# Moving the last chunks of the kernel-matrix split to GpSimd, and reshuffling the summed, halved and cast slots of the DLRM tower

A Trainium2 kernel in raw Bass, reviewed for correctness before it was run.

## The reference

~~~python
import numpy as np
import jax
import jax.numpy as jnp
def _softmax(x, axis=-1):
    return jax.nn.softmax(x, axis=axis)
def _gelu(x):
    return jax.nn.gelu(x, approximate=True)
def _silu(x):
    return jax.nn.silu(x)
def _sigmoid(x):
    return jax.nn.sigmoid(x)
def _layernorm(x, axis=-1, eps=1e-05):
    m = jnp.mean(x, axis=axis, keepdims=True)
    v = jnp.var(x, axis=axis, keepdims=True)
    return (x - m) / jnp.sqrt(v + eps)
def _scatter_add(tgt, idx, src, axis=0):
    return tgt.at[idx].add(src)
def _segment_sum(src, seg, n):
    return jax.ops.segment_sum(src, seg, n)
kernel_name = 'mk_dlrm_tower_d1_rec_r8_17b2c2'
def setup_inputs(seed: int=0):
    np.random.seed(seed)
    _w = jnp.asarray
    def _rec_inputs():
        import jax
        import jax.numpy as jnp
        _tk = jax.random.key(seed)
        dense_ctx = jax.random.normal(jax.random.fold_in(_tk, 190), (2048, 16), jnp.float32)
        ids = jnp.stack([jax.random.randint(jax.random.fold_in(_tk, 200 + f), (2048,), 0, v, jnp.int32) for f, v in enumerate([1000, 125000, 12500, 1250, 12500, 125000, 1000, 12500, 125000, 1000, 1000, 1250, 12500, 12500, 1250, 1000, 1250, 12500, 1250, 12500, 1000, 1000, 1000, 12500, 1250, 1250, 1250, 1000, 1250, 1000, 1000, 1000])], axis=1)
        tbl_0 = 0.05 * jax.random.normal(jax.random.fold_in(_tk, 500 + 0), (1000, 64), jnp.float32)
        tbl_1 = 0.05 * jax.random.normal(jax.random.fold_in(_tk, 500 + 1), (125000, 64), jnp.float32)
        tbl_2 = 0.05 * jax.random.normal(jax.random.fold_in(_tk, 500 + 2), (12500, 64), jnp.float32)
        tbl_3 = 0.05 * jax.random.normal(jax.random.fold_in(_tk, 500 + 3), (1250, 64), jnp.float32)
        tbl_4 = 0.05 * jax.random.normal(jax.random.fold_in(_tk, 500 + 4), (12500, 64), jnp.float32)
        tbl_5 = 0.05 * jax.random.normal(jax.random.fold_in(_tk, 500 + 5), (125000, 64), jnp.float32)
        tbl_6 = 0.05 * jax.random.normal(jax.random.fold_in(_tk, 500 + 6), (1000, 64), jnp.float32)
        tbl_7 = 0.05 * jax.random.normal(jax.random.fold_in(_tk, 500 + 7), (12500, 64), jnp.float32)
        tbl_8 = 0.05 * jax.random.normal(jax.random.fold_in(_tk, 500 + 8), (125000, 64), jnp.float32)
        tbl_9 = 0.05 * jax.random.normal(jax.random.fold_in(_tk, 500 + 9), (1000, 64), jnp.float32)
        tbl_10 = 0.05 * jax.random.normal(jax.random.fold_in(_tk, 500 + 10), (1000, 64), jnp.float32)
        tbl_11 = 0.05 * jax.random.normal(jax.random.fold_in(_tk, 500 + 11), (1250, 64), jnp.float32)
        tbl_12 = 0.05 * jax.random.normal(jax.random.fold_in(_tk, 500 + 12), (12500, 64), jnp.float32)
        tbl_13 = 0.05 * jax.random.normal(jax.random.fold_in(_tk, 500 + 13), (12500, 64), jnp.float32)
        tbl_14 = 0.05 * jax.random.normal(jax.random.fold_in(_tk, 500 + 14), (1250, 64), jnp.float32)
        tbl_15 = 0.05 * jax.random.normal(jax.random.fold_in(_tk, 500 + 15), (1000, 64), jnp.float32)
        tbl_16 = 0.05 * jax.random.normal(jax.random.fold_in(_tk, 500 + 16), (1250, 64), jnp.float32)
        tbl_17 = 0.05 * jax.random.normal(jax.random.fold_in(_tk, 500 + 17), (12500, 64), jnp.float32)
        tbl_18 = 0.05 * jax.random.normal(jax.random.fold_in(_tk, 500 + 18), (1250, 64), jnp.float32)
        tbl_19 = 0.05 * jax.random.normal(jax.random.fold_in(_tk, 500 + 19), (12500, 64), jnp.float32)
        tbl_20 = 0.05 * jax.random.normal(jax.random.fold_in(_tk, 500 + 20), (1000, 64), jnp.float32)
        tbl_21 = 0.05 * jax.random.normal(jax.random.fold_in(_tk, 500 + 21), (1000, 64), jnp.float32)
        tbl_22 = 0.05 * jax.random.normal(jax.random.fold_in(_tk, 500 + 22), (1000, 64), jnp.float32)
        tbl_23 = 0.05 * jax.random.normal(jax.random.fold_in(_tk, 500 + 23), (12500, 64), jnp.float32)
        tbl_24 = 0.05 * jax.random.normal(jax.random.fold_in(_tk, 500 + 24), (1250, 64), jnp.float32)
        tbl_25 = 0.05 * jax.random.normal(jax.random.fold_in(_tk, 500 + 25), (1250, 64), jnp.float32)
        tbl_26 = 0.05 * jax.random.normal(jax.random.fold_in(_tk, 500 + 26), (1250, 64), jnp.float32)
        tbl_27 = 0.05 * jax.random.normal(jax.random.fold_in(_tk, 500 + 27), (1000, 64), jnp.float32)
        tbl_28 = 0.05 * jax.random.normal(jax.random.fold_in(_tk, 500 + 28), (1250, 64), jnp.float32)
        tbl_29 = 0.05 * jax.random.normal(jax.random.fold_in(_tk, 500 + 29), (1000, 64), jnp.float32)
        tbl_30 = 0.05 * jax.random.normal(jax.random.fold_in(_tk, 500 + 30), (1000, 64), jnp.float32)
        tbl_31 = 0.05 * jax.random.normal(jax.random.fold_in(_tk, 500 + 31), (1000, 64), jnp.float32)
        _rk = jax.random.fold_in(_tk, 7)
        W_top1 = 0.0441942 * jax.random.normal(jax.random.fold_in(_tk, 801), (512, 512), jnp.float32)
        W_top2 = 0.0441942 * jax.random.normal(jax.random.fold_in(_tk, 802), (512, 256), jnp.float32)
        W_top3 = 0.0625 * jax.random.normal(jax.random.fold_in(_tk, 803), (256, 1), jnp.float32)
        b_top1 = jnp.zeros((512,), jnp.float32)
        b_top2 = jnp.zeros((256,), jnp.float32)
        return (dense_ctx, ids, tbl_0, tbl_1, tbl_2, tbl_3, tbl_4, tbl_5, tbl_6, tbl_7, tbl_8, tbl_9, tbl_10, tbl_11, tbl_12, tbl_13, tbl_14, tbl_15, tbl_16, tbl_17, tbl_18, tbl_19, tbl_20, tbl_21, tbl_22, tbl_23, tbl_24, tbl_25, tbl_26, tbl_27, tbl_28, tbl_29, tbl_30, tbl_31, W_top1, b_top1, W_top2, b_top2, W_top3)
    dense_ctx, ids, tbl_0, tbl_1, tbl_2, tbl_3, tbl_4, tbl_5, tbl_6, tbl_7, tbl_8, tbl_9, tbl_10, tbl_11, tbl_12, tbl_13, tbl_14, tbl_15, tbl_16, tbl_17, tbl_18, tbl_19, tbl_20, tbl_21, tbl_22, tbl_23, tbl_24, tbl_25, tbl_26, tbl_27, tbl_28, tbl_29, tbl_30, tbl_31, W_top1, b_top1, W_top2, b_top2, W_top3 = _rec_inputs()
    def _L0_rec_setup():
        import jax, jax.numpy as jnp
        import numpy as np
        B = 256
        NUM_FIELDS = 32
        EMBED = 64
        P = NUM_FIELDS * (NUM_FIELDS - 1) // 2
        _ROW, _COL = np.triu_indices(NUM_FIELDS, k=1)
        ROW_IDX = jnp.asarray(_ROW, dtype=jnp.int32)
        COL_IDX = jnp.asarray(_COL, dtype=jnp.int32)
        key = jax.random.key(seed)
        k1, k2 = jax.random.split(key)
        emb_inputs = jax.random.normal(k1, (B, NUM_FIELDS, EMBED), dtype=jnp.float32)
        fan_in = P * EMBED
        fan_out = EMBED
        std = float(np.sqrt(2.0 / (fan_in + fan_out)))
        kernel = jax.random.normal(k2, (EMBED, P, EMBED), dtype=jnp.float32) * std
        return {'emb_inputs': emb_inputs, 'kernel': kernel}
    _L0_rec_all = _L0_rec_setup()
    _L0_rec_in = {k: v for k, v in _L0_rec_all.items() if k in ('kernel',)}
    del _L0_rec_all
    return {'dense_ctx': dense_ctx, 'ids': ids, 'tbl_0': tbl_0, 'tbl_1': tbl_1, 'tbl_2': tbl_2, 'tbl_3': tbl_3, 'tbl_4': tbl_4, 'tbl_5': tbl_5, 'tbl_6': tbl_6, 'tbl_7': tbl_7, 'tbl_8': tbl_8, 'tbl_9': tbl_9, 'tbl_10': tbl_10, 'tbl_11': tbl_11, 'tbl_12': tbl_12, 'tbl_13': tbl_13, 'tbl_14': tbl_14, 'tbl_15': tbl_15, 'tbl_16': tbl_16, 'tbl_17': tbl_17, 'tbl_18': tbl_18, 'tbl_19': tbl_19, 'tbl_20': tbl_20, 'tbl_21': tbl_21, 'tbl_22': tbl_22, 'tbl_23': tbl_23, 'tbl_24': tbl_24, 'tbl_25': tbl_25, 'tbl_26': tbl_26, 'tbl_27': tbl_27, 'tbl_28': tbl_28, 'tbl_29': tbl_29, 'tbl_30': tbl_30, 'tbl_31': tbl_31, 'W_top1': W_top1, 'b_top1': b_top1, 'W_top2': W_top2, 'b_top2': b_top2, 'W_top3': W_top3, 'L0_rec_kernel': _L0_rec_in['kernel']}
def reference(dense_ctx, ids, tbl_0, tbl_1, tbl_2, tbl_3, tbl_4, tbl_5, tbl_6, tbl_7, tbl_8, tbl_9, tbl_10, tbl_11, tbl_12, tbl_13, tbl_14, tbl_15, tbl_16, tbl_17, tbl_18, tbl_19, tbl_20, tbl_21, tbl_22, tbl_23, tbl_24, tbl_25, tbl_26, tbl_27, tbl_28, tbl_29, tbl_30, tbl_31, W_top1, b_top1, W_top2, b_top2, W_top3, L0_rec_kernel):
    import jax
    import jax.numpy as jnp
    def _L0_rec_ref(emb_inputs, kernel):
        import jax, jax.numpy as jnp
        import numpy as np
        B = 256
        NUM_FIELDS = 32
        EMBED = 64
        P = NUM_FIELDS * (NUM_FIELDS - 1) // 2
        _ROW, _COL = np.triu_indices(NUM_FIELDS, k=1)
        ROW_IDX = jnp.asarray(_ROW, dtype=jnp.int32)
        COL_IDX = jnp.asarray(_COL, dtype=jnp.int32)
        p = emb_inputs[:, ROW_IDX]
        q = emb_inputs[:, COL_IDX]
        return jnp.einsum('bne,hne,bnh->bn', p, kernel, q)
    e = jnp.stack([tbl_0[ids[:, 0]], tbl_1[ids[:, 1]], tbl_2[ids[:, 2]], tbl_3[ids[:, 3]], tbl_4[ids[:, 4]], tbl_5[ids[:, 5]], tbl_6[ids[:, 6]], tbl_7[ids[:, 7]], tbl_8[ids[:, 8]], tbl_9[ids[:, 9]], tbl_10[ids[:, 10]], tbl_11[ids[:, 11]], tbl_12[ids[:, 12]], tbl_13[ids[:, 13]], tbl_14[ids[:, 14]], tbl_15[ids[:, 15]], tbl_16[ids[:, 16]], tbl_17[ids[:, 17]], tbl_18[ids[:, 18]], tbl_19[ids[:, 19]], tbl_20[ids[:, 20]], tbl_21[ids[:, 21]], tbl_22[ids[:, 22]], tbl_23[ids[:, 23]], tbl_24[ids[:, 24]], tbl_25[ids[:, 25]], tbl_26[ids[:, 26]], tbl_27[ids[:, 27]], tbl_28[ids[:, 28]], tbl_29[ids[:, 29]], tbl_30[ids[:, 30]], tbl_31[ids[:, 31]]], axis=1)
    z = _L0_rec_ref(e, L0_rec_kernel)
    z = z.reshape(z.shape[0], -1)
    h = jnp.concatenate([z, dense_ctx], axis=1)
    h = jnp.maximum(h @ W_top1 + b_top1, 0.0)
    h = jnp.maximum(h @ W_top2 + b_top2, 0.0)
    y = h @ W_top3
    return y
_drawn_inputs = setup_inputs
def setup_inputs(seed=0):
    import zlib
    import numpy as np
    out = dict(_drawn_inputs(seed))
    spreads = {'b_top1': (0.0, 0.1), 'b_top2': (0.0, 0.1)}
    factors = {'tbl_0': 8.0,
     'tbl_1': 8.0,
     'tbl_2': 8.0,
     'tbl_3': 8.0,
     'tbl_4': 8.0,
     'tbl_5': 8.0,
     'tbl_6': 8.0,
     'tbl_7': 8.0,
     'tbl_8': 8.0,
     'tbl_9': 8.0,
     'tbl_10': 8.0,
     'tbl_11': 8.0,
     'tbl_12': 8.0,
     'tbl_13': 8.0,
     'tbl_14': 8.0,
     'tbl_15': 8.0,
     'tbl_16': 8.0,
     'tbl_17': 8.0,
     'tbl_18': 8.0,
     'tbl_19': 8.0,
     'tbl_20': 8.0,
     'tbl_21': 8.0,
     'tbl_22': 8.0,
     'tbl_23': 8.0,
     'tbl_24': 8.0,
     'tbl_25': 8.0,
     'tbl_26': 8.0,
     'tbl_27': 8.0,
     'tbl_28': 8.0,
     'tbl_29': 8.0,
     'tbl_30': 8.0,
     'tbl_31': 8.0,
     'L0_rec_kernel': 8.0}
    for name, (base, spread) in spreads.items():
        noise = np.random.default_rng([zlib.crc32(name.encode()), seed]).standard_normal(out[name].shape)
        drawn = base * np.exp(spread * noise) if base else spread * noise
        out[name] = jnp.asarray(drawn.astype(out[name].dtype))
    for name, factor in factors.items():
        out[name] = (out[name] * factor).astype(out[name].dtype)
    return out
~~~

## The kernel before

This version passed the check below.

~~~python
from contextlib import ExitStack
import concourse.bass as bass
from concourse import mybir
ALU = mybir.AluOpType
ACT = mybir.ActivationFunctionType
AX_X = mybir.AxisListType.X
F32 = mybir.dt.float32
F32R = mybir.dt.float32r
I32 = mybir.dt.int32
U32 = mybir.dt.uint32
P = 128
BANK = 512
QF = 4
SLOT = 16
QUAD_LEADS = (1, 1, 1, 1, 1, 1, 1, 1)
MLP_LEADS = (1, 1, 1, 1, 1, 1, 1, 1, 1)
LOW_AFTER = (1, 2, 3, 5)
WITHIN_AT = {7: 0, 18: 2, 26: 4, 31: 6, 32: 6}
T_RING = 3
SHARED_RING = 3
SUMMED_RING = 2
ACT_PAIRS = 8
K_LEAD, K_STEP = 10, 2
K_AHEAD = 3
MLP_SLOTS = ((0, 5), (0, 10), (0, 16), (0, 22), (0, 29), (1, 5), (1, 10), (1, 16), (1, 22))
GATHER_FROM, GATHER_STEP = 0.5, 0.85
FOLD = 8
KRING = 5
def plan(fields):
    quads = fields // QF
    kinds = [(i, j) for i in range(quads) for j in range(i + 1, quads)]
    for s, i in WITHIN_AT.items():
        kinds.insert(s, (i, None))
    slots, n = [], 0
    for i, j in kinds:
        if j is None:
            quad = [QF * i, QF * i + QF]
            crossing = [(q + a, q + b) for q in quad for a in (0, 1) for b in (2, 3)]
            beside = [(q + a, q + a + 1) for q in quad for a in (0, 2)]
            last = [s for s, x in WITHIN_AT.items() if x == i]
            pairs = crossing + beside if len(last) == 1 else crossing if len(slots) == last[0] else beside
        else:
            pairs = [(QF * i + a, QF * j + b) for a in range(QF) for b in range(QF)]
        slots.append((n, pairs, i, j))
        n += len(pairs)
    assert n == fields * (fields - 1) // 2 and len(slots) % T_RING == 0
    return slots
def runs(pairs):
    out = []
    for m, (i, _) in enumerate(pairs):
        if out and out[-1][0] == i:
            out[-1][2] += 1
        else:
            out.append([i, m, 1])
    return out
def dlrm_tower(nc, dense, ids, tables, W1, b1, W2, b2, W3, KT, out):
    B, DC = dense.shape
    NF = len(tables)
    D = tables[0].shape[1]
    H1, H2 = W2.shape
    TILES = B // P
    BODIES = TILES // 2
    NP = NF * (NF - 1) // 2
    QUADS = NF // QF
    KC = W1.shape[0] // P
    M1, M2 = H1 // P, H2 // P
    PB = 2 * P
    SLOTS = plan(NF)
    NS = len(SLOTS)
    assert NP + DC == KC * P and M1 == KC and D == P // 2 and TILES % 2 == 0
    uses = [[s for s, (_, pairs, _, _) in enumerate(SLOTS) if any(i // QF == q for i, _ in pairs)] for q in range(QUADS)]
    first_use, last_use = [min(x) for x in uses], [max(x) for x in uses]
    ERING = 4
    TR_AT = {1: (0, 2), 3: (0, 3), 8: (0, 4), 14: (0, 5), 20: (0, 6), 24: (0, 7), 27: (1, 0), 31: (1, 1)}
    CAST_AT = {3: (0, 4), 8: (0, 5), 14: (0, 6), 18: (0, 7), 21: (1, 0), 24: (1, 1), 28: (1, 2), 31: (1, 3)}
    START_CAST_AT = {0: 2, 2: 3}
    for s, (ahead, q) in TR_AT.items():
        before = q + QUADS * ahead - ERING
        assert before < 0 or s >= last_use[before]
        assert s < first_use[q] + NS * ahead
    GATHERS_AT = {}
    for q in range(QUADS):
        at = min(s for s, (_, _, i, j) in enumerate(SLOTS) if q in ((i, i + 1) if j is None else (j,)))
        GATHERS_AT.setdefault(at, []).append(q)
    WHOLE = [4, 12, 20]
    HALVED = [0, 8, 16, 24, 28, 30]
    SUMMED = sorted(WHOLE + HALVED)
    SHARED = [s for s in range(NS) if s not in SUMMED]
    assert all(len(SLOTS[s][1]) == SLOT for s in SUMMED)
    assert 2 * len(SUMMED) % SUMMED_RING == 0 and 2 * len(SHARED) % SHARED_RING == 0
    STEPS = D // FOLD
    def place(u, s):
        if s in SHARED:
            return (len(SHARED) * u + SHARED.index(s)) % SHARED_RING
        return SHARED_RING + (len(SUMMED) * u + SUMMED.index(s)) % SUMMED_RING
    def by_slot(items):
        at = {}
        for s, *item in items:
            at.setdefault(s % NS, []).append((s // NS, *item))
        return at
    SUM_AT = by_slot([(k + 3, k) for k in SUMMED])
    FOLD_AT = by_slot([(k + 4, k) for k in SUMMED])
    REDUCE_AT = by_slot([(k + 1 + (k + 1 in SUMMED), k) for k in SHARED])
    PAST = 1 + max(s for at in (SUM_AT, FOLD_AT, REDUCE_AT) for s in at if any(x[0] for x in at[s]))
    MLP = [("z", 1)] + [("layer1", m) for m in range(M1)] + [("layer2", m) for m in range(M2)] + [("layer3", 0), ("z", 0)]
    BATCHES = len(MLP)
    MLP_AT = {at: batch for batch, at in enumerate(MLP_SLOTS)}
    assert len(MLP_AT) == BATCHES and not any(s in TR_AT or s in SUM_AT for _, s in MLP_AT)
    QUAD_EVAC_AT = {(s - lead) % NS: (x[0] - (s < lead), x[1]) for (s, x), lead in zip(TR_AT.items(), QUAD_LEADS)}
    MLP_EVAC_AT = {(u, s - lead): batch for ((u, s), batch), lead in zip(MLP_AT.items(), MLP_LEADS)}
    def quads_before(s):
        return sum(x <= s for x in TR_AT)
    def batches_before(u, s):
        return sum(at < (u, s) for at in MLP_AT)
    ctx = ExitStack()
    with ctx:
        def sb(name, shape, dt):
            return ctx.enter_context(nc.sbuf_tensor(name, shape, dt))
        def sem(name):
            return ctx.enter_context(nc.semaphore(name))
        kst = sb("kst", [P, NP * D], F32R)
        E = sb("E", [P, 2, NF, D], F32)
        nat = sb("nat", [P, 2, QF, 2, D], F32R)
        eA = sb("eA", [P, ERING, QF, P], F32R)
        eB = sb("eB", [P, ERING, QF, P], F32R)
        prod = sb("prod", [P, SHARED_RING + SUMMED_RING, SLOT * D], F32)
        z = sb("z", [P, 2, KC * P], F32)
        mlp = sb("mlp", [P, (KC + M1 + M2) * PB + KC * H1 + M1 * H2], F32)
        mlp_at = 0
        def part(blocks, width):
            nonlocal mlp_at
            mlp_at += blocks * width
            return mlp[:, mlp_at - blocks * width:mlp_at].rearrange("p (k c) -> p k c", k=blocks)
        zT, h1T, h2T, w1, w2 = part(KC, PB), part(M1, PB), part(M2, PB), part(KC, H1), part(M1, H2)
        raw = [mlp[0:D, r * SLOT * D:(r + 1) * SLOT * D] for r in range(KRING)]
        w3 = sb("w3", [P, M2], F32)
        b1c = sb("b1c", [P, M1], F32)
        b2c = sb("b2c", [P, M2], F32)
        identr = sb("identr", [P, P], F32R)
        ident = identr[:, :].bitcast(F32)
        ident_start = z[:, 0, 0:P]
        idx = sb("idx", [P, 2, NF], I32)
        y = sb("y", [1, PB], F32)
        T = ctx.enter_context(nc.psum_tensor("T", [P, T_RING, SLOT * D], F32))
        psE = psM = ctx.enter_context(nc.psum_tensor("psE", [P, BANK], F32))
        psZ = ctx.enter_context(nc.psum_tensor("psZ", [P, SLOT, FOLD], F32))
        idx_in = [sem(f"idx_in{u}") for u in range(2)]
        gathered = [[sem(f"gathered{u}_{q}") for q in range(QUADS)] for u in range(2)]
        dense_in = [sem(f"dense_in{u}") for u in range(2)]
        weights_in = sem("weights_in")
        k_in = [sem(f"k_in{r}") for r in range(KRING)]
        kh_done = sem("kh_done")
        k_done = sem("k_done")
        ident_0 = sem("ident_0")
        ident_1 = sem("ident_1")
        identr_done = sem("identr_done")
        cast_done = sem("cast_done")
        low_done = sem("low_done")
        e_transposed = sem("e_transposed")
        a_done = sem("a_done")
        b_done = [sem(f"b_done{r}") for r in range(ERING)]
        t_ready = sem("t_ready")
        mult_done = sem("mult_done")
        dve_reduced = sem("dve_reduced")
        act_reduced = sem("act_reduced")
        summed = sem("summed")
        folded = sem("folded")
        halved = sem("halved")
        mlp_pe = sem("mlp_pe")
        mlp_act = sem("mlp_act")
        y_out = sem("y_out")
        def share(size):
            return size - ACT_PAIRS * size // SLOT
        def k_cols(s):
            return slice(SLOTS[s][0] * D, (SLOTS[s][0] + len(SLOTS[s][1])) * D)
        def k_before(s, lead):
            upto = [min(NS, lead + K_STEP * x) for x in (s - 1, s)]
            return range(upto[0] if s else 0, upto[1])
        def bodies(eng, body):
            body(0, True, False)
            with eng.Fori(1, BODIES - 1) as b:
                body(b, False, False)
            body(BODIES - 1, False, True)
        def ordinal(b, batch):
            return (b - 1) * BATCHES + 1 + batch
        END = ordinal(BODIES, 0)
        def free_bank(i):
            return T[:, i // 2, i % 2 * BANK:(i % 2 + 1) * BANK]
        def z_read(b, u):
            return ordinal(b, BATCHES - 1) + 1 if u == 0 else ordinal(b + 1, 0) + 1
        block = ctx.enter_context(nc.Block())
        @block.sync
        def _(sp):
            def load_k(c):
                if c >= KRING:
                    sp.wait_ge(k_done, c - KRING + 1)
                sp.dma_start(raw[c % KRING][:, 0:len(SLOTS[c][1]) * D], KT[:, k_cols(c)]).then_inc(k_in[c % KRING], 16)
            def load_idx(t, u):
                sp.dma_start(idx[:, u, :], ids[bass.ts(t, P), :]).then_inc(idx_in[u], 16)
            def load_dense(t, u):
                sp.dma_start(z[:, u, NP:NP + DC], dense[bass.ts(t, P), :]).then_inc(dense_in[u], 16)
            def swap_halves(Q, r):
                sp.wait_ge(a_done, Q + 1)
                sp.dma_start(eB[0:D, r].bitcast(F32), eA[D:P, r].bitcast(F32)).then_inc(b_done[r], 16)
                sp.dma_start(eB[D:P, r].bitcast(F32), eA[0:D, r].bitcast(F32)).then_inc(b_done[r], 16)
            def store_y(b, more=0):
                sp.wait_ge(mlp_act, ordinal(b, BATCHES - 2) + 1 + more)
                sp.dma_start(out[:, bass.ts(b - 1, PB)], y[:, :]).then_inc(y_out, 16)
            load_idx(0, 0)
            for c in range(KRING):
                load_k(c)
            load_idx(1, 1)
            for c in range(KRING, K_LEAD):
                load_k(c)
            swap_halves(0, 0)
            def body(b, first, last):
                for u in range(2):
                    t = 2 * b + u
                    for s in range(NS):
                        if first and u == 0:
                            for c in k_before(s, K_LEAD + KRING):
                                if c >= K_LEAD:
                                    load_k(c)
                            if s == 0:
                                swap_halves(1, 1)
                            if s == 2:
                                load_dense(0, 0)
                                load_dense(1, 1)
                            if s == 13:
                                sp.wait_ge(k_done, NS)
                                sp.dma_start(w1[:, :, :], W1.rearrange("(k p) m -> p k m", p=P)).then_inc(weights_in, 16)
                                sp.dma_start(w2[:, :, :], W2.rearrange("(k p) m -> p k m", p=P)).then_inc(weights_in, 16)
                                sp.dma_start(w3[:, :], W3).then_inc(weights_in, 16)
                                sp.dma_start(b1c[:, :], b1).then_inc(weights_in, 16)
                                sp.dma_start(b2c[:, :], b2).then_inc(weights_in, 16)
                        if s == (12, 30)[u] and not (first and u == 0) and not (last and u == 1):
                            sp.wait_ge(mlp_pe, z_read(b - 1 + u, 1 - u))
                            load_dense(t + 1, 1 - u)
                        if s == 26 and not last:
                            sp.wait_ge(mult_done, NS * t + max(GATHERS_AT) + 1)
                            load_idx(t + 2, u)
                        if s in TR_AT:
                            ahead, q = TR_AT[s]
                            if not (last and u == 1 and ahead):
                                swap_halves(QUADS * (t + ahead) + q, q % ERING)
                        if u == 1 and s == 26 and not first:
                            store_y(b)
            bodies(sp, body)
            store_y(BODIES, 1)
            sp.wait_ge(y_out, 16 * BODIES)
        @block.gpsimd
        def _(pool):
            def gather(u, start, end):
                for f in range(start, end):
                    nc.gpsimd.indirect_dma_start(
                        out=E[:, u, f, :], out_offset=None, in_=tables[f],
                        in_offset=bass.IndirectOffsetOnAxis(ap=idx[:, u, f:f + 1].bitcast(U32), axis=0),
                    ).then_inc(gathered[u][f // QF], 16)
            def low(Q, u, q):
                pool.wait_ge(cast_done, Q + 1)
                nc.gpsimd.tensor_tensor(nat[:, q % 2, :, 1, :], E[:, u, QF * q:QF * q + QF, :],
                                        nat[:, q % 2, :, 0, :].bitcast(F32), ALU.subtract).then_inc(low_done, 1)
            nc.gpsimd.memset(ident_start, 0.0).then_inc(ident_0, 1)
            pool.wait_ge(idx_in[0], 16)
            gather(0, 0, QF)
            pool.wait_ge(ident_0, 1)
            nc.gpsimd.affine_select(out=ident_start, in_=ident_start, compare_op=ALU.not_equal, fill=1.0,
                                    base=0, pattern=[[-1, P]], channel_multiplier=1).then_inc(ident_1, 1)
            for q in range(1, QUADS):
                gather(0, QF * q, QF * q + QF)
                if q in LOW_AFTER:
                    Q = LOW_AFTER.index(q)
                    low(Q, 0, Q)
            def halve(t, u, s):
                pool.wait_ge(mult_done, NS * t + s + 1)
                x = prod[:, place(u, s), :].rearrange("p (n h) -> p n h", h=D)
                nc.gpsimd.tensor_tensor(x[:, :, 0:D // 2], x[:, :, 0:D // 2], x[:, :, D // 2:D], ALU.add).then_inc(halved, 1)
            ORDER = [(k + 1, "halve", k) for k in HALVED] + [(0, "low", (0, 3))]
            ORDER += [(at + 1, "low", which) for at, which in CAST_AT.items() if at + 1 < 28]
            ORDER += [(GATHER_FROM + GATHER_STEP * f, "gather", f) for f in range(NF)]
            ORDER.sort(key=lambda x: x[0])
            def body(b, first, last):
                for u in range(2):
                    t = 2 * b + u
                    more = not (last and u == 1)
                    if not (first and u == 0):
                        low(QUADS * t + 2, u, 2)
                    if more:
                        pool.wait_ge(idx_in[1 - u], 16 * (b + 1 + u))
                        if not (first and u == 0):
                            pool.wait_ge(mult_done, NS * t)
                    for _, what, x in ORDER:
                        if what == "low" and (more or not x[0]) and not (first and u == 0 and x == (0, 3)):
                            low(QUADS * (t + x[0]) + x[1], u ^ x[0], x[1])
                        if what == "gather" and more:
                            gather(1 - u, x, x + 1)
                        if what == "halve" and not (first and u == 0):
                            halve(t, u, x)
            bodies(pool, body)
        @block.scalar
        def _(act):
            def cast_k(cs):
                for c in cs:
                    act.wait_ge(k_in[c % KRING], 16 * (c // KRING + 1))
                    nc.scalar.activation(kst[0:D, k_cols(c)], raw[c % KRING][:, 0:len(SLOTS[c][1]) * D],
                                         ACT.Copy).then_inc(kh_done, 1)
            def cast(Q, b, u, q, start=False):
                act.wait_ge(gathered[u][q], 16 * QF * (b + 1))
                if not start:
                    act.wait_ge(e_transposed, Q - 1)
                nc.scalar.activation(nat[:, q % 2, :, 0, :], E[:, u, QF * q:QF * q + QF, :],
                                     ACT.Copy).then_inc(cast_done, 1)
            def evacuate_quad(Q, q):
                act.wait_ge(e_transposed, Q + 1)
                fields = min(QF, NF - 1 - QF * q)
                nc.scalar.activation(eA[:, q % ERING, 0:fields, :],
                                     psE[:, 0:fields * P].rearrange("p (f b) -> p f b", b=P),
                                     ACT.Copy).then_inc(a_done, 1)
            def mlp_evacuate(b, batch):
                act.wait_ge(mlp_pe, ordinal(b, batch) + 1)
                what, m = MLP[batch]
                if what == "z":
                    last = nc.scalar.activation(zT[:, :, m * P:(m + 1) * P], psM[:, :].rearrange("p (k b) -> p k b", k=KC), ACT.Copy)
                elif what == "layer1":
                    last = nc.scalar.activation(h1T[:, m, :], psM[:, 0:PB], ACT.Relu, bias=b1c[:, m:m + 1])
                elif what == "layer2":
                    last = nc.scalar.activation(h2T[:, m, :], psM[:, 0:PB], ACT.Relu, bias=b2c[:, m:m + 1])
                else:
                    last = nc.scalar.activation(y[:, :], psM[0:1, 0:PB], ACT.Copy)
                last.then_inc(mlp_act, 1)
            def reduce(t, u, s):
                n, size = SLOTS[s][0], len(SLOTS[s][1])
                act.wait_ge(mult_done, NS * t + s + 1)
                for m in range(share(size), size):
                    x = prod[:, place(u, s), m * D:(m + 1) * D]
                    last = nc.scalar.activation(x, x, ACT.Copy, accum_out=z[:, u, n + m:n + m + 1])
                last.then_inc(act_reduced, 1)
            cast_k(range(0, 5))
            cast(0, 0, 0, 0, start=True)
            cast_k(range(5, 8))
            evacuate_quad(0, 0)
            cast_k(range(8, 9))
            cast(1, 0, 0, 1, start=True)
            def body(b, first, last):
                for u in range(2):
                    t = 2 * b + u
                    more = not (last and u == 1)
                    for s in range(NS):
                        if first and u == 0:
                            cast_k(c for c in k_before(s, K_LEAD + K_AHEAD) if c >= 9)
                            if s == 0:
                                evacuate_quad(1, 1)
                            if s in START_CAST_AT:
                                cast(START_CAST_AT[s], 0, 0, START_CAST_AT[s])
                        if s in QUAD_EVAC_AT:
                            ahead, q = QUAD_EVAC_AT[s]
                            if more or not ahead:
                                evacuate_quad(QUADS * (t + ahead) + q, q)
                        if s in CAST_AT:
                            ahead, q = CAST_AT[s]
                            if more or not ahead:
                                bb, uu = (b, u) if not ahead else (b, 1) if u == 0 else (b + 1, 0)
                                cast(QUADS * (t + ahead) + q, bb, uu, q)
                        batch = MLP_EVAC_AT.get((u, s))
                        if first and batch == BATCHES - 1:
                            act.wait_ge(weights_in, 5 * 16)
                        if batch is not None and (batch == BATCHES - 1 or not first):
                            mlp_evacuate(b, batch)
                        if u == 1 and s == 31 and not first:
                            act.wait_ge(y_out, 16 * b)
                        if s == 0 and not (first):
                            act.wait_ge(mlp_pe, z_read(b - 1, u))
                        if s in SHARED:
                            reduce(t, u, s)
            bodies(act, body)
            act.wait_ge(mlp_pe, END + 2)
            nc.scalar.activation(zT[:, :, P:PB], free_bank(0).rearrange("p (k b) -> p k b", k=KC), ACT.Copy).then_inc(mlp_act, 1)
            for m in range(M1):
                last = nc.scalar.activation(h1T[:, m, 0:P], psM[:, m * P:(m + 1) * P], ACT.Relu, bias=b1c[:, m:m + 1])
            last.then_inc(mlp_act, 1)
            for m in range(M1):
                act.wait_ge(mlp_pe, END + 3 + m)
                nc.scalar.activation(h1T[:, m, P:PB], free_bank(1 + m)[:, 0:P], ACT.Relu, bias=b1c[:, m:m + 1]).then_inc(mlp_act, 1)
            for m in range(M2):
                act.wait_ge(mlp_pe, END + 3 + M1 + m)
                nc.scalar.activation(h2T[:, m, :], free_bank((5 + m) % 6)[:, 0:PB], ACT.Relu, bias=b2c[:, m:m + 1]).then_inc(mlp_act, 1)
            act.wait_ge(mlp_pe, END + 3 + M1 + M2)
            nc.scalar.activation(y[:, :], free_bank(1)[0:1, 0:PB], ACT.Copy).then_inc(mlp_act, 1)
        @block.vector
        def _(dve):
            def low_k(c):
                dve.wait_ge(kh_done, c + 1)
                nc.vector.tensor_tensor(kst[D:P, k_cols(c)], raw[c % KRING][:, 0:len(SLOTS[c][1]) * D],
                                        kst[0:D, k_cols(c)].bitcast(F32), ALU.subtract).then_inc(k_done, 1)
            def multiply(b, t, u, s, first):
                _, pairs, i, j = SLOTS[s]
                for q in GATHERS_AT.get(s, []):
                    dve.wait_ge(gathered[u][q], 16 * QF * (b + 1))
                dve.wait_ge(t_ready, NS * t + s + 1)
                early = first and u == 0
                if s in SUMMED:
                    k = SUMMED.index(s)
                    if not (early and k < SUMMED_RING):
                        dve.wait_ge(summed, len(SUMMED) * t + k - SUMMED_RING + 1)
                else:
                    k = SHARED.index(s)
                    if not (early and k < SHARED_RING):
                        before = len(SHARED) * t + k - SHARED_RING + 1
                        dve.wait_ge(act_reduced, before)
                        dve.wait_ge(dve_reduced, before)
                p, t_slot = prod[:, place(u, s), :], T[:, s % T_RING, :]
                if j is not None:
                    last = nc.vector.tensor_tensor(
                        p.rearrange("p (i x) -> p i x", i=QF), t_slot.rearrange("p (i x) -> p i x", i=QF),
                        E[:, u, QF * j:QF * j + QF, :].rearrange("p f h -> p (f h)").unsqueeze(1).broadcast_to([P, QF, QF * D]),
                        ALU.mult)
                else:
                    two = E[:, u, QF * i:QF * i + 2 * QF, :]
                    x = 0
                    if len(pairs) >= SLOT // 2:
                        x = 8 * D
                        last = nc.vector.tensor_tensor(
                            p[:, 0:x].rearrange("p (q i x) -> p q i x", q=2, i=2), t_slot[:, 0:x].rearrange("p (q i x) -> p q i x", q=2, i=2),
                            two.rearrange("p (q f) h -> p q (f h)", q=2)[:, :, 2 * D:4 * D].unsqueeze(2).broadcast_to([P, 2, 2, 2 * D]),
                            ALU.mult)
                    if len(pairs) != SLOT // 2:
                        y = x + QF * D
                        last = nc.vector.tensor_tensor(
                            p[:, x:y].rearrange("p (k h) -> p k h", k=QF), t_slot[:, x:y].rearrange("p (k h) -> p k h", k=QF),
                            two.rearrange("p (k a) h -> p k a h", a=2)[:, :, 1, :], ALU.mult)
                last.then_inc(mult_done, 1)
            def reduce(t, u, s):
                n, size = SLOTS[s][0], len(SLOTS[s][1])
                k = share(size)
                dve.wait_ge(mult_done, NS * t + s + 1)
                nc.vector.tensor_reduce(z[:, u, n:n + k], prod[:, place(u, s), 0:k * D].rearrange("p (n h) -> p n h", h=D),
                                        AX_X, ALU.add).then_inc(dve_reduced, 1)
            def fold(t, u, s):
                n, size = SLOTS[s][0], len(SLOTS[s][1])
                k = SUMMED.index(s)
                dve.wait_ge(summed, len(SUMMED) * t + k + 1)
                nc.vector.tensor_reduce(z[:, u, n:n + size], psZ[:, :, :],
                                        AX_X, ALU.add).then_inc(folded, 1)
            def after_slot(t, u, s, first, past=False):
                for back, k in FOLD_AT.get(s, []):
                    if not (first and back) and not (past and not back):
                        fold(t - back, u ^ back, k)
                for back, k in REDUCE_AT.get(s, []):
                    if not (first and back) and not (past and not back):
                        reduce(t - back, u ^ back, k)
            for c in range(3):
                low_k(c)
            dve.wait_ge(ident_1, 1)
            nc.vector.tensor_copy(identr[:, :], ident_start).then_inc(identr_done, 1)
            def body(b, first, last):
                for u in range(2):
                    t = 2 * b + u
                    for s in range(NS):
                        if first and u == 0:
                            for c in k_before(s, K_LEAD):
                                if c >= 3:
                                    low_k(c)
                        multiply(b, t, u, s, first)
                        if s == 1 and not first:
                            dve.wait_ge(mlp_pe, z_read(b - 1, u))
                        after_slot(t, u, s, first and u == 0)
            bodies(dve, body)
            for s in range(PAST):
                after_slot(TILES, 0, s, False, past=True)
        @block.tensor
        def _(pe):
            def transpose_quad(Q, q, batches=None):
                pe.wait_ge(low_done, Q + 1)
                if not (isinstance(Q, int) and Q == 0):
                    pe.wait_ge(a_done, Q)
                if batches is not None:
                    pe.wait_ge(mlp_act, batches)
                for f in range(min(QF, NF - 1 - QF * q)):
                    last = nc.tensor.transpose(psE[:, f * P:(f + 1) * P].bitcast(F32R),
                                               nat[:, q % 2, f, :, :].rearrange("p a h -> p (a h)"), identr[:, :])
                last.then_inc(e_transposed, 1)
            def products(t, s, first):
                n, pairs = SLOTS[s][0], SLOTS[s][1]
                if first:
                    pe.wait_ge(k_done, s + 1)
                for q in range(QUADS):
                    if first_use[q] == s:
                        pe.wait_ge(b_done[q % ERING], 32 * (QUADS // ERING * t + q // ERING + 1))
                if not (first and s < T_RING):
                    pe.wait_ge(mult_done, NS * t + s - T_RING + 1)
                for i, m, w in runs(pairs):
                    o = T[:, s % T_RING, m * D:(m + w) * D]
                    rhs = kst[:, (n + m) * D:(n + m + w) * D]
                    nc.tensor.matmul(o, eA[:, i // QF % ERING, i % QF, :], rhs, start=True, stop=False)
                    last = nc.tensor.matmul(o, eB[:, i // QF % ERING, i % QF, :], rhs, start=False, stop=True)
                last.then_inc(t_ready, 1)
            def sum_products(t, u, s):
                j = SUMMED.index(s)
                steps = D // FOLD
                if s in HALVED and not (isinstance(t, int) and t == 0):
                    steps //= 2
                    pe.wait_ge(halved, len(HALVED) * (t - 1) + HALVED.index(s) + 1)
                else:
                    pe.wait_ge(mult_done, NS * t + s + 1)
                if not (isinstance(t, int) and t == 0 and j == 0):
                    pe.wait_ge(folded, len(SUMMED) * t + j)
                for k in range(steps):
                    x = prod[:, place(u, s), :].rearrange("p (n h) -> p n h", h=D)[:, :, k * FOLD:(k + 1) * FOLD]
                    last = nc.tensor.matmul(psZ[:, :, :], ident, x, start=(k == 0), stop=(k == steps - 1))
                last.then_inc(summed, 1)
            def transpose_z(t, u, b, bank):
                pe.wait_ge(dve_reduced, len(SHARED) * (t + 1))
                pe.wait_ge(act_reduced, len(SHARED) * (t + 1))
                pe.wait_ge(folded, len(SUMMED) * (t + 1))
                pe.wait_ge(dense_in[u], 16 * (b + 1 if u == 0 else b))
                for k in range(KC):
                    last = nc.tensor.transpose(bank[:, k * P:(k + 1) * P], z[:, u, k * P:(k + 1) * P], ident)
                last.then_inc(mlp_pe, 1)
            def layer(o, w, src, blocks, ready=None):
                for k in range(blocks):
                    if ready is not None:
                        pe.wait_ge(mlp_act, ready + k)
                    last = nc.tensor.matmul(o, w(k), src[:, k, :], start=(k == 0), stop=(k == blocks - 1))
                last.then_inc(mlp_pe, 1)
            def mlp_batch(b, batch, quads):
                what, m = MLP[batch]
                pe.wait_ge(a_done, quads)
                if not (isinstance(b, int) and b == 0):
                    pe.wait_ge(mlp_act, ordinal(b, batch))
                if what == "z":
                    transpose_z(2 * b - m, m, b, psM)
                elif what == "layer1":
                    layer(psM[:, 0:PB], lambda k: w1[:, k, m * P:(m + 1) * P], zT, KC)
                elif what == "layer2":
                    layer(psM[:, 0:PB], lambda k: w2[:, k, m * P:(m + 1) * P], h1T, M1)
                else:
                    layer(psM[0:1, 0:PB], lambda k: w3[:, k:k + 1], h2T, M2)
            pe.wait_ge(identr_done, 1)
            transpose_quad(0, 0)
            transpose_quad(1, 1)
            def body(b, first, last):
                for u in range(2):
                    t = 2 * b + u
                    more = not (last and u == 1)
                    for s in range(NS):
                        products(t, s, first and u == 0)
                        if s in TR_AT:
                            ahead, q = TR_AT[s]
                            if more or not ahead:
                                batches = batches_before(u, s)
                                if first and batches < BATCHES:
                                    batches = None
                                else:
                                    batches = ordinal(b, batches)
                                transpose_quad(QUADS * (t + ahead) + q, q, batches)
                        for back, k in SUM_AT.get(s, []):
                            if not (first and u == 0 and back):
                                sum_products(t - back, u ^ back, k)
                        if (u, s) in MLP_AT:
                            batch = MLP_AT[u, s]
                            if first and batch == BATCHES - 1:
                                pe.wait_ge(weights_in, 5 * 16)
                            if batch == BATCHES - 1 or not first:
                                mlp_batch(b, batch, QUADS * t + 2 + quads_before(s))
            bodies(pe, body)
            def layer1_even(m):
                for k in range(KC):
                    last = nc.tensor.matmul(psM[:, m * P:(m + 1) * P], w1[:, k, m * P:(m + 1) * P], zT[:, k, 0:P],
                                            start=(k == 0), stop=(k == KC - 1))
                return last
            pe.wait_ge(mlp_act, END)
            for m in range(M1 // 2):
                layer1_even(m)
            for s in range(PAST):
                for back, k in SUM_AT.get(s, []):
                    if back:
                        sum_products(TILES - back, 1, k)
            for m in range(M1 // 2, M1):
                last = layer1_even(m)
            last.then_inc(mlp_pe, 1)
            transpose_z(TILES - 1, 1, BODIES, free_bank(0))
            pe.wait_ge(mlp_act, END + 1)
            for m in range(M1):
                layer(free_bank(1 + m)[:, 0:P], lambda k: w1[:, k, m * P:(m + 1) * P], zT[:, :, P:PB], KC)
            for m in range(M2):
                layer(free_bank((5 + m) % 6)[:, 0:PB], lambda k: w2[:, k, m * P:(m + 1) * P], h1T, M1, END + 3)
            layer(free_bank(1)[0:1, 0:PB], lambda k: w3[:, k:k + 1], h2T, M2, END + 3 + M1)
def kernel(**inputs):
    import numpy as np
    import concourse.bacc as bacc
    from concourse.bass_utils import run_bass_kernel_spmd
    nc = bacc.Bacc("TRN2", target_bir_lowering=False, num_devices=1)
    arrays = {}
    def given(name, a):
        a = np.ascontiguousarray(a)
        arrays[name] = a
        return nc.dram_tensor(name, a.shape, mybir.dt.from_np(a.dtype), kind="ExternalInput").ap()
    fields = inputs["ids"].shape[1]
    args = [given(n, inputs[n]) for n in ("dense_ctx", "ids")]
    args.append([given(f"tbl_{f}", inputs[f"tbl_{f}"]) for f in range(fields)])
    order = [i * (fields - 1) - i * (i - 1) // 2 + j - i - 1 for _, pairs, _, _ in plan(fields) for i, j in pairs]
    W1 = np.asarray(inputs["W_top1"])
    args += [given("W_top1", np.concatenate([W1[order], W1[len(order):]])), given("b_top1", np.asarray(inputs["b_top1"]).reshape(-1, P).T),
             given("W_top2", inputs["W_top2"]), given("b_top2", np.asarray(inputs["b_top2"]).reshape(-1, P).T),
             given("W_top3", np.asarray(inputs["W_top3"]).reshape(-1, P).T)]
    k = np.asarray(inputs["L0_rec_kernel"])
    args.append(given("K_T", k.transpose(2, 1, 0)[:, order].reshape(k.shape[2], -1)))
    batch = inputs["ids"].shape[0]
    out = nc.dram_tensor("y_out_dram", (1, batch), F32, kind="ExternalOutput").ap()
    dlrm_tower(nc, *args, out)
    r = run_bass_kernel_spmd(nc, [arrays], core_ids=[0])
    return r.results[0]["y_out_dram"].reshape(batch, 1)
~~~

## The change

The residual half of the pairwise kernel matrix, `raw - kst_hi`, was computed for all 33 chunks on VectorE during the first tile. The change gives chunks 28 to 32 to GpSimd under a new semaphore `k_done_pool`, and raises `K_LEAD` to 11 so that VectorE finishes its share sooner. It also makes slot 1 a halved slot in place of slot 0, sums slot 16 whole on TensorE, and moves one quad cast from slot 3 to slot 4 to even out engine load.

~~~diff
--- before.py
+++ after.py
@@ -19,10 +19,11 @@
 T_RING = 3
 SHARED_RING = 3
 SUMMED_RING = 2
 ACT_PAIRS = 8
-K_LEAD, K_STEP = 10, 2
+K_LEAD, K_STEP = 11, 2
 K_AHEAD = 3
+K_GPSIMD, K_GPSIMD_AT = 28, 14.9
 MLP_SLOTS = ((0, 5), (0, 10), (0, 16), (0, 22), (0, 29), (1, 5), (1, 10), (1, 16), (1, 22))
 GATHER_FROM, GATHER_STEP = 0.5, 0.85
 FOLD = 8
 KRING = 5
@@ -71,9 +72,9 @@
     uses = [[s for s, (_, pairs, _, _) in enumerate(SLOTS) if any(i // QF == q for i, _ in pairs)] for q in range(QUADS)]
     first_use, last_use = [min(x) for x in uses], [max(x) for x in uses]
     ERING = 4
     TR_AT = {1: (0, 2), 3: (0, 3), 8: (0, 4), 14: (0, 5), 20: (0, 6), 24: (0, 7), 27: (1, 0), 31: (1, 1)}
-    CAST_AT = {3: (0, 4), 8: (0, 5), 14: (0, 6), 18: (0, 7), 21: (1, 0), 24: (1, 1), 28: (1, 2), 31: (1, 3)}
+    CAST_AT = {4: (0, 4), 8: (0, 5), 14: (0, 6), 18: (0, 7), 21: (1, 0), 24: (1, 1), 28: (1, 2), 31: (1, 3)}
     START_CAST_AT = {0: 2, 2: 3}
     for s, (ahead, q) in TR_AT.items():
         before = q + QUADS * ahead - ERING
         assert before < 0 or s >= last_use[before]
@@ -81,10 +82,10 @@
     GATHERS_AT = {}
     for q in range(QUADS):
         at = min(s for s, (_, _, i, j) in enumerate(SLOTS) if q in ((i, i + 1) if j is None else (j,)))
         GATHERS_AT.setdefault(at, []).append(q)
-    WHOLE = [4, 12, 20]
-    HALVED = [0, 8, 16, 24, 28, 30]
+    WHOLE = [4, 12, 16, 20]
+    HALVED = [1, 8, 24, 28, 30]
     SUMMED = sorted(WHOLE + HALVED)
     SHARED = [s for s in range(NS) if s not in SUMMED]
     assert all(len(SLOTS[s][1]) == SLOT for s in SUMMED)
     assert 2 * len(SUMMED) % SUMMED_RING == 0 and 2 * len(SHARED) % SHARED_RING == 0
@@ -150,8 +151,9 @@
         weights_in = sem("weights_in")
         k_in = [sem(f"k_in{r}") for r in range(KRING)]
         kh_done = sem("kh_done")
         k_done = sem("k_done")
+        k_done_pool = sem("k_done_pool")
         ident_0 = sem("ident_0")
         ident_1 = sem("ident_1")
         identr_done = sem("identr_done")
         cast_done = sem("cast_done")
@@ -226,9 +228,10 @@
                             if s == 2:
                                 load_dense(0, 0)
                                 load_dense(1, 1)
                             if s == 13:
-                                sp.wait_ge(k_done, NS)
+                                sp.wait_ge(k_done, K_GPSIMD)
+                                sp.wait_ge(k_done_pool, NS - K_GPSIMD)
                                 sp.dma_start(w1[:, :, :], W1.rearrange("(k p) m -> p k m", p=P)).then_inc(weights_in, 16)
                                 sp.dma_start(w2[:, :, :], W2.rearrange("(k p) m -> p k m", p=P)).then_inc(weights_in, 16)
                                 sp.dma_start(w3[:, :], W3).then_inc(weights_in, 16)
                                 sp.dma_start(b1c[:, :], b1).then_inc(weights_in, 16)
@@ -274,11 +277,17 @@
             def halve(t, u, s):
                 pool.wait_ge(mult_done, NS * t + s + 1)
                 x = prod[:, place(u, s), :].rearrange("p (n h) -> p n h", h=D)
                 nc.gpsimd.tensor_tensor(x[:, :, 0:D // 2], x[:, :, 0:D // 2], x[:, :, D // 2:D], ALU.add).then_inc(halved, 1)
+            def low_k():
+                for c in range(K_GPSIMD, NS):
+                    pool.wait_ge(kh_done, c + 1)
+                    nc.gpsimd.tensor_tensor(kst[D:P, k_cols(c)], raw[c % KRING][:, 0:len(SLOTS[c][1]) * D],
+                                            kst[0:D, k_cols(c)].bitcast(F32), ALU.subtract).then_inc(k_done_pool, 1)
             ORDER = [(k + 1, "halve", k) for k in HALVED] + [(0, "low", (0, 3))]
             ORDER += [(at + 1, "low", which) for at, which in CAST_AT.items() if at + 1 < 28]
             ORDER += [(GATHER_FROM + GATHER_STEP * f, "gather", f) for f in range(NF)]
+            ORDER.append((K_GPSIMD_AT, "k", None))
             ORDER.sort(key=lambda x: x[0])
             def body(b, first, last):
                 for u in range(2):
                     t = 2 * b + u
@@ -291,8 +300,10 @@
                             pool.wait_ge(mult_done, NS * t)
                     for _, what, x in ORDER:
                         if what == "low" and (more or not x[0]) and not (first and u == 0 and x == (0, 3)):
                             low(QUADS * (t + x[0]) + x[1], u ^ x[0], x[1])
+                        if what == "k" and first and u == 0:
+                            low_k()
                         if what == "gather" and more:
                             gather(1 - u, x, x + 1)
                         if what == "halve" and not (first and u == 0):
                             halve(t, u, x)
@@ -457,9 +468,9 @@
                     t = 2 * b + u
                     for s in range(NS):
                         if first and u == 0:
                             for c in k_before(s, K_LEAD):
-                                if c >= 3:
+                                if 3 <= c < K_GPSIMD:
                                     low_k(c)
                         multiply(b, t, u, s, first)
                         if s == 1 and not first:
                             dve.wait_ge(mlp_pe, z_read(b - 1, u))
@@ -481,9 +492,12 @@
                 last.then_inc(e_transposed, 1)
             def products(t, s, first):
                 n, pairs = SLOTS[s][0], SLOTS[s][1]
                 if first:
-                    pe.wait_ge(k_done, s + 1)
+                    if s < K_GPSIMD:
+                        pe.wait_ge(k_done, s + 1)
+                    else:
+                        pe.wait_ge(k_done_pool, s - K_GPSIMD + 1)
                 for q in range(QUADS):
                     if first_use[q] == s:
                         pe.wait_ge(b_done[q % ERING], 32 * (QUADS // ERING * t + q // ERING + 1))
                 if not (first and s < T_RING):
~~~

## The check

The check is the build for the chip, then a run in the instruction-level simulator with its race detector on. The run must end, and the outputs must be finite and agree with the reference within bounds. The ways it can end:

A. it passes
B. a data race: two accesses to the same memory (SBUF, PSUM or DRAM) that nothing orders, a PSUM bank conflict among them
C. a semaphore race: a wait that different increments can meet, or an increment or clear that is not ordered with a wait and can change what the wait sees
D. deadlock or hang: instructions wait on each other for ever, whether the build finds the cycle, the simulator stops, or the run times out
E. NaN or inf turns up in an output or on the way
F. wrong values: finite, but they differ from the reference by more than the check allows
G. a read of memory that was never written or still holds another tile's data, or an access out of bounds
H. the build refuses the kernel: no space, an operand or instruction that the hardware rules do not allow, or a check of the builder such as low-precision accumulation
I. the chip stops the program with an error

## The review, before the run

**`k_done` counts.** VectorE now increments only for c = 0..27, so the total is 28.
- `load_k(c)` waits for c-4, so its largest wait is 28, at c = 32.
- SP waits `k_done >= 28`, and PE waits s+1 only for s < 28.
- `k_done_pool` reaches 5. SP waits for 5, and PE for s-27, which is 1..5 for slots 28..32.
- No wait is left on the old 33.

**Raw ring and the weights that alias it.** Chunks 28..32 are the last users of the five raw slots, so no `load_k` follows them. The next writers are the w1/w2 DMAs, after `sp.wait_ge(k_done_pool, NS - K_GPSIMD)`. Pool waited `kh_done >= c + 1`, so ACT's reads are ordered too. The first zT write comes after `weights_in`.

**`kst`.** Pool and VectorE write disjoint columns. PE's later tiles are covered by its first-tile waits.

**Start-up cycle with `K_LEAD = 11`.**
- SP's `load_k(10)` before `swap_halves(0, 0)` needs k_done 6. That needs ACT's cast of chunk 5, which depends only on the gather of quad 0, on its own load and on earlier chunks.
- In general, SP slot s loads up to 15+2s and needs VectorE chunk 10+2s, which VectorE does at slot s before `multiply`.
- ACT slot s casts up to 13+2s, loaded at SP slot s-1 (for s = 0, at SP slot 0).
- The chunk ranges join without a gap: 0..10 then 11.. on SP, 0..8 then 9.. on ACT.

**Pool position 14.9.**
- Ahead of it are gathers 0..16 and the lows of quads 4 and 5. The latter needs ACT slot 8.
- `kh_done` reaches 33 at ACT slot 10. That needs load 32 at SP slot 9 and VectorE chunk 27 at slot 9.
- None of these needs Pool's later work or SP slot 13, so there is no cycle.

**Slot sets.**
- SUMMED is [1,4,8,12,16,20,24,28,30], still 9, and SHARED is 24. Both ring asserts hold.
- SUM_AT is 4,7,11,15,19,23,27,31,0. It misses the MLP slots 5,10,16,22,29.
- PAST stays 2.
- Halves run 5 per tile from tile 1, 75 in all. The final wait is 5*14+5 = 75.
- Slot 16 takes all eight steps and waits on `mult_done`, because it is no longer in HALVED.

**Rings.**
- Shared `multiply(5)` needs the reduction of slot 0. VectorE does it after slot 2 and ACT at slot 0.
- Summed `multiply(8)` needs the sum of slot 1, done at PE slot 4. In later tiles PE waits there for Pool's halve at position 2.
- The fold of slot 1 at VectorE slot 5 follows that sum.

**z.**
- Slot 0 is now written by ACT during slot 0. The `z_read` wait precedes `reduce` in that same iteration.
- VectorE's first write for the tile is at slot 2, after its wait at slot 1.
- In tile 0 these columns overlap `ident_start`. `mult_done >= 1` follows `t_ready`, and PE had waited for `identr_done`, so the identity copy is finished.

**Cast moved to slot 4.** It needs `e_transposed >= Q - 1`, already implied by the evacuation at ACT slot 0. Pool's low follows at 5 and PE consumes it at slot 8. Cast and low orders stay monotone.

**Least trusted place.** Pool's `low_k` reads partitions 0..63 and writes `kst[D:P]`, 64..127.
- Both inputs start at partition 0, so the equal-start rule for `tensor_tensor` inputs holds.
- The Trainium skill's GPSIMD Engine Reference says elementwise work stays on each core's native partitions. It also lists reach by quadrant, and cores 0..3 there reach 64..127.
- Its rule about Pool reading another core's fresh output does not bite, because only PE reads these rows.
- No builder rule shown forbids the shifted output. The f32r output dtype is already used by `low`.

**Numerics.** The split subtraction and the sums are the same arithmetic, up to fp32 summation order.

A 85%, B 4%, C 1%, D 3%, E 1%, F 2%, G 1%, H 3%, I 0%.

Forecast: A

## The result

The version failed with a data race.

~~~text
RaceCondition: Serialization hazard (Pool instruction with Q7 core 4 writing SBUF partitions 64-79 then Pool instruction with Q7 core 0 writing SBUF partitions 64-79): the earlier instruction is Pool instruction #55 and engine Pool is only synchronized with Pool instructions through #50 when the current instruction issues; two Q7 cores both reading, or both writing, the same 16 SBUF partitions at the same time can corrupt data and hang the Pool engine (seen on trn2 hardware). Make the Pool engine wait for the earlier instruction's completion before it issues the current one.
Earlier instruction:
I-534 :  PL TensorTensor wait:S[cast_done]>=6 out=[dt.float32r@nat_set+576:[[1024, 128], [128, 4], [1, 64]]] in=[dt.float32@E_set+1280:[[4096, 128], [1, 256]], dt.float32@nat_set+512:[[1024, 128], [128, 4], [1, 64]]] op=AluOpType.subtract  update:S[low_done]++1
Current instruction:
I-557 :  PL TensorTensor wait:S[kh_done]>=29 out=[dt.float32r@kst_set+2059520:[[31744, 64], [1, 1024]]] in=[dt.float32@mlp_set+3072:[[5632, 64], [1, 1024]], dt.float32@kst_set+27904:[[31744, 64], [1, 1024]]] op=AluOpType.subtract  update:S[k_done_pool]++1
~~~

## The repair

A later version passed the same check. Against the failing version:

~~~diff
--- before.py
+++ after.py
@@ -22,7 +22,7 @@
 ACT_PAIRS = 8
 K_LEAD, K_STEP = 11, 2
 K_AHEAD = 3
-K_GPSIMD, K_GPSIMD_AT = 28, 14.9
+K_GPSIMD, K_GPSIMD_AT = 28, 14.96
 MLP_SLOTS = ((0, 5), (0, 10), (0, 16), (0, 22), (0, 29), (1, 5), (1, 10), (1, 16), (1, 22))
 GATHER_FROM, GATHER_STEP = 0.5, 0.85
 FOLD = 8
@@ -195,7 +195,10 @@
         def _(sp):
             def load_k(c):
                 if c >= KRING:
-                    sp.wait_ge(k_done, c - KRING + 1)
+                    if c - KRING < K_GPSIMD:
+                        sp.wait_ge(k_done, c - KRING + 1)
+                    else:
+                        sp.wait_ge(k_done_pool, c - KRING - K_GPSIMD + 1)
                 sp.dma_start(raw[c % KRING][:, 0:len(SLOTS[c][1]) * D], KT[:, k_cols(c)]).then_inc(k_in[c % KRING], 16)
             def load_idx(t, u):
                 sp.dma_start(idx[:, u, :], ids[bass.ts(t, P), :]).then_inc(idx_in[u], 16)
@@ -278,11 +281,13 @@
                 pool.wait_ge(mult_done, NS * t + s + 1)
                 x = prod[:, place(u, s), :].rearrange("p (n h) -> p n h", h=D)
                 nc.gpsimd.tensor_tensor(x[:, :, 0:D // 2], x[:, :, 0:D // 2], x[:, :, D // 2:D], ALU.add).then_inc(halved, 1)
-            def low_k():
+            def low_k(quads):
+                pool.wait_ge(low_done, quads)
                 for c in range(K_GPSIMD, NS):
                     pool.wait_ge(kh_done, c + 1)
                     nc.gpsimd.tensor_tensor(kst[D:P, k_cols(c)], raw[c % KRING][:, 0:len(SLOTS[c][1]) * D],
                                             kst[0:D, k_cols(c)].bitcast(F32), ALU.subtract).then_inc(k_done_pool, 1)
+                pool.wait_ge(k_done_pool, NS - K_GPSIMD)
             ORDER = [(k + 1, "halve", k) for k in HALVED] + [(0, "low", (0, 3))]
             ORDER += [(at + 1, "low", which) for at, which in CAST_AT.items() if at + 1 < 28]
             ORDER += [(GATHER_FROM + GATHER_STEP * f, "gather", f) for f in range(NF)]
@@ -302,7 +307,7 @@
                         if what == "low" and (more or not x[0]) and not (first and u == 0 and x == (0, 3)):
                             low(QUADS * (t + x[0]) + x[1], u ^ x[0], x[1])
                         if what == "k" and first and u == 0:
-                            low_k()
+                            low_k(4 + sum(at + 1 < K_GPSIMD_AT for at, x in CAST_AT.items() if x[1] >= 4 and not x[0]))
                         if what == "gather" and more:
                             gather(1 - u, x, x + 1)
                         if what == "halve" and not (first and u == 0):
~~~

## Which parts matter

Each of these was run through the same check:

- only the part of the repair at lines 25 to 25 (from `K_GPSIMD, K_GPSIMD_AT = 28, 14.9`) of the failing version: failed with a data race, as before
- only the part of the repair at lines 198 to 198 (from `sp.wait_ge(k_done, c - KRING + 1)`) of the failing version: failed with a data race, as before
- only the part of the repair at lines 286 to 286 (from `ORDER = [(k + 1, "halve", k) for k in HALVED] + [(0, "low", (0, 3))]`) of the failing version: failed with a data race, as before
- the repair without its part at lines 25 to 25 (from `K_GPSIMD, K_GPSIMD_AT = 28, 14.9`) of the failing version: passed the check
- the repair without its part at lines 198 to 198 (from `sp.wait_ge(k_done, c - KRING + 1)`) of the failing version: passed the check
- the repair without its part at lines 286 to 286 (from `ORDER = [(k + 1, "halve", k) for k in HALVED] + [(0, "low", (0, 3))]`) of the failing version: failed with a data race, as before

## Why

**The fault.** The new Pool function `low_k` has inputs on partitions 0 to 63, `raw[c % KRING]` and `kst[0:D, k_cols(c)]`. It writes partitions 64 to 127, `kst[D:P, k_cols(c)]`. The message shows what that means for the cores: Q7 core 0, whose own partitions are 0 to 15, writes partitions 64-79.

The other party is a full-width Pool instruction. `low` writes `nat[:, q % 2, :, 1, :]` on all 128 partitions, and there core 4 writes 64-79. The bytes differ, but the 16 partitions are the same. Program order on Pool does not separate them: by the Trainium skill's "GPSIMD Engine Reference", a core starts the next instruction once its own share is done, while other cores may still be writing.

**Which two instructions.** I-534 waits `cast_done>=6` and reads `E_set+1280`. Since 5·4·64 = 1280, it is `low` for quad 5, at position 9 of `ORDER` (cast at slot 8, plus one). I-557 waits `kh_done>=29`, so it is chunk 28. Its output offset is 64·31744 + 27904 = 2059520. It is the first instruction of `low_k`, at position 14.9. Between the two stand only gathers.

**Why no wait orders them.** The only wait Pool makes after I-534 and up to I-557 is `kh_done>=29`.
- ACT casts chunk 28 at slot 8, after `evacuate_quad(4, 4)` at slot 7. That evacuation waits for quad 4's transpose, which waits for quad 4's `low`.
- So the wait proves quad 4's `low` complete and no later one.
- Quad 5's `low` is first waited on by PE at slot 14.

This fits "through #50" against #55. Gathers 6 to 9, at positions 5.6 to 8.15, lie between the two `low` instructions, which makes them five apart.

**A second hazard on the other side.** Quad 6's `low` sits at position 15, after `low_k`, and again writes all partitions. Its wait, `cast_done >= 7`, says nothing of `k_done_pool`. Core 4 could therefore start while core 0 is still writing chunk 32's rows.

**The repair.** Two waits bracket the block.
- `pool.wait_ge(low_done, quads)` gets 4 + 2 = 6, which means every `low` through quad 5 has finished.
- `pool.wait_ge(k_done_pool, NS - K_GPSIMD)` holds Pool until all five chunks are written.

Both wait on completion semaphores, which is what the tool asks for, so they cure the overlap and do not merely hide it.

**What the runs decide.** The trailing wait alone still failed with a data race. The repair without it also failed, so it is needed and is not enough by itself. The move to 14.96 and the `load_k` branch each proved unnecessary: dropping either one passed. The `load_k` branch is never taken, because c - KRING is at most 27.

**Not settled.** The text of the race without the trailing wait is not printed, so quad 6's `low` as its second party is a reading of the code. Two cases were not run: the repair with only the leading wait taken out, and the two waits alone with both unnecessary parts dropped.

## On a chip

The tool says that two Q7 cores writing the same 16 partitions at once "can corrupt data and hang the Pool engine (seen on trn2 hardware)", so harm on a chip is possible, and that claim rests on the message alone. The Trainium skill's "GPSIMD Engine Reference" supports the premise that consecutive Pool instructions are no barrier between cores, but the harm it measured is a stale read, not two writers. No chip run of this kernel is shown.

## The review in hindsight

The review named the right place, "Pool's `low_k` reads partitions 0..63 and writes `kst[D:P]`, 64..127", and then closed it too early. It stopped at "Its rule about Pool reading another core's fresh output does not bite, because only PE reads these rows." That sentence is true, but it tested one form of the hazard, a read after a write of the same bytes. No other overlap between cores was examined.

It also wrote that "cores 0..3 there reach 64..127". That already implies cores 0 to 3 doing the writing in partitions that cores 4 to 7 own. The missing question was what else on Pool writes those partitions around it: `low`, which writes all 128 partitions, at position 9 before and position 15 after.

The reach table it leaned on concerns addressing for descriptors and cross-partition work. It says nothing about two cores writing at once.

Following `kh_done >= 29` back through ACT slot 8 would have shown that it stops at quad 4's `low`. The exact rule, two cores writing the same 16 partitions, is stated by the tool message; the skill page gives only the unsynchronised cores. The review's counts, deadlock and ring checks are not contradicted by any run, but it gave B only 4%.

## What to carry to other kernels

When an elementwise instruction moves from VectorE to GpSimd, compare its input partitions with its output partitions. If the inputs start at partition 0 and the output starts in a later block of 16, as here, a Q7 core writes partitions that another core owns, and Pool's program order does not separate it from other Pool instructions in which a different core writes those partitions, even when the bytes differ. Check what Pool has provably finished before the shifted block and what it may start during it, and not the adjacent instruction alone: here seven gathers stood between the two that raced. The repair put a completion wait on each side, and without the second it still failed.
